# A change to a kernel

A Trainium2 kernel in raw Bass. Each change is traced through the code before it is run; then its result is given, and at the end why.

## The inputs

From the reference program:

~~~python
kernel_name = 'mk_adaln_ffn_d2_seqx_r4_6e709a'
~~~

The reference program's inputs, by name, type and shape:

~~~text
x: float32 [4, 512, 512]
fside_BxSxS_0: float32 [4, 512, 512]
cond_512: float32 [4, 128]
L0_cond_w: float32 [512]
L0_cond_u: float32 [512]
L0_ffn_router_w: float32 [512, 8]
L0_ffn_gate_w: float32 [8, 512, 512]
L0_ffn_up_w: float32 [8, 512, 512]
L0_ffn_down_w: float32 [8, 512, 512]
L0_ffn_shared_gate_w: float32 [512, 512]
L0_ffn_shared_up_w: float32 [512, 512]
L0_ffn_shared_down_w: float32 [512, 512]
L1_cond_w: float32 [512]
L1_cond_u: float32 [512]
L1_ffn_w1: float32 [2048, 512]
L1_ffn_w2: float32 [512, 2048]
~~~

## The kernel

This version passes the check below. Parts that the changes do not touch are left out, as marked.

~~~python
from contextlib import ExitStack
import concourse.bass as bass
from concourse import mybir
F32 = mybir.dt.float32
BF16 = mybir.dt.bfloat16
I32 = mybir.dt.int32
U32 = mybir.dt.uint32
ALU = mybir.AluOpType
ACT = mybir.ActivationFunctionType
AX = mybir.AxisListType
P = 128
FAR = 3.0e38
MAGIC = 12582912.0
EPS = 1e-5
TINY = 2.0 ** -60
class Steps:
    def __init__(self, eng, sem):
        self.eng, self.sem, self.base, self.n = eng, sem, 0, 0
    def mark(self, ins):
        self.n += 1
        ins.then_inc(self.sem, 1)
    def settle(self):
        self.eng.wait_ge(self.sem, self.base + self.n)
    def enter(self, i, per, first=0):
        self.start, self.per = self.base + self.n, per
        self.base, self.n = i * per + (self.start - first * per), 0
    def leave(self, count):
        assert self.n == self.per, (self.n, self.per)
        self.base, self.n = self.start + count * self.per, 0
def build(nc, x, xt, ft, cond, pvec, router, shared_w, expert_w, w1t, w2t, out, slot_rows, slot_out):
    B, KC, _, T = xt.shape
    C = KC * P
    TD = cond.shape[1]
    E = expert_w.shape[0]
    F = expert_w.shape[4]
    FF = w1t.shape[2]
    KF = F // P
    KG = FF // P
    TQ = T // P
    NT = B * TQ
    NCH = B * KC
    NS = NT + E - 1
    NU = 2 * NT
    WE = 3 * KC * F
    W = T + 1
    FIRST = 4
    STEPS_A = NT + FIRST + 1
    REST = 2
# ... lines 49 to 51 left out
    rows_v = slot_rows.rearrange("(s p) c -> s p c", p=P)
    moe_v = slot_out.rearrange("(s p) c -> s p c", p=P)
    f_v = ft.rearrange("b k p t -> (b k) p t")
    xt_v = xt.rearrange("b k p t -> (b k) p t")
    def chunk_at(z):
        if z < NCH:
            return z
        n = z - REST
        return n if NCH <= n < 2 * NCH else None
    def ytok_tiles(k):
        b, c = k // 4, k % 4
        if b == B - 1:
            return [4 * b + q for q in ((0,), (1, 2, 3), (), ())[c]]
        return [k]
    def units_of(s):
        if s < 12:
            return [s]
        if s < 14:
            return [2 * s - 12, 2 * s - 11]
        return [u for u in (2 * s - 12, 2 * s - 11) if u < NU]
    def ratios_of(s):
        return [2 * s, 2 * s + 1] if s < 2 else [s + 2] if s + 2 < NCH else []
    def w_rows(u):
        return w2t[:, u, :] if u < NT else w1t[:, (u - NT) // 4, (u - NT) % 4 * 512:((u - NT) % 4 + 1) * 512]
    with ExitStack() as ctx:
        def sb(name, shape, dt=F32):
            return ctx.enter_context(nc.sbuf_tensor(name, shape, dt))
        def sem(name):
            return ctx.enter_context(nc.semaphore(name))
        resid = sb("resid", [P, NT * C])
        ytok = sb("ytok", [P, NT * C])
        r1tok = ytok
        region = sb("region", [P, 2 * KC * T * 2])
        y0T = region[:, 0:2 * KC * T].rearrange("p (a k t) -> p a k t", a=2, k=KC)
        yslot = region[:, 0:2 * KC * T].rearrange("p (a t) -> p a t", t=T)
# ... lines 87 to 105 left out
        zero = work[:, 3, :]
# ... lines 107 to 111 left out
        rs = work[:, 8, 0:240].rearrange("p (k s) -> p k s", k=10)
        oE = work[:, 9:11, :]
        cmp3 = work[0:1, 9, 0:384].rearrange("p (a s e) -> p a s e", a=2, e=8)
# ... lines 115 to 123 left out
        iota_s = sb("iota_s", [P, 24])
# ... lines 125 to 140 left out
        tabi = sb("tabi", [1, 3, 32], I32)
# ... lines 142 to 146 left out
        half = sb("half", [P, 1])
        rowid = sb("rowid", [P, NT], U32)
        wq = sb("wq", [P, 2, 8])
        sc = sb("sc", [P, 2, 16])
        rsc = sb("rsc", [P, NT])
        rsc1 = sb("rsc1", [P, NT])
        bank = [ctx.enter_context(nc.psum_tensor(f"bank{i}", [P, 512], F32)) for i in range(8)]
        GPS = bank[0:2]
        UPS = bank[2:4]
        DPS, YPS, CPS, MPS = bank[4:8]
        XPS = MPS
        HTP = UPS[1]
# ... lines 159 to 171 left out
        s_zero = sem("s_zero")
# ... lines 173 to 208 left out
        s_pos = sem("s_pos")
        s_scat = sem("s_scat")
        s_tab = sem("s_tab")
        s_wsum = sem("s_wsum")
        s_sq = sem("s_sq")
        s_rms = sem("s_rms")
        s_wl = sem("s_wl")
        s_xe = [sem("s_xe0"), sem("s_xe1")]
        s_xetr = sem("s_xetr")
        s_xeT = sem("s_xeT")
        s_ehtr = sem("s_ehtr")
        s_ehT = sem("s_ehT")
        s_eo = sem("s_eo")
        s_oe = sem("s_oe")
        s_ost = [sem("s_ost0"), sem("s_ost1")]
        s_rtr = sem("s_rtr")
        s_rev = sem("s_rev")
        s_wr = [sem("s_wr0"), sem("s_wr1")]
        s_wrnd = sem("s_wrnd")
        s_tern = sem("s_tern")
        s_mo = [sem(f"s_mo{j}") for j in range(4)]
        s_x1 = sem("s_x1")
        s_t1 = sem("s_t1")
        s_sc1 = sem("s_sc1")
        s_rnd1 = sem("s_rnd1")
        s_q1 = sem("s_q1")
        s_q1tr = sem("s_q1tr")
        s_q1T = [sem("s_q1T0"), sem("s_q1T1")]
        s_q1Ta = sem("s_q1Ta")
        s_hh = sem("s_hh")
        s_gelu = sem("s_gelu")
        s_y1 = sem("s_y1")
        s_amax = sem("s_amax")
        s_rnd = sem("s_rnd")
# ... lines 243 to 250 left out
        N_CONST = 17
        def late(a, n):
            return wexp[:, a * 512:(a + n) * 512]
        gel = late(0, 8).rearrange("p (a f) -> p a f", a=2)
        t1 = late(8, 2).rearrange("p (a c) -> p a c", a=2)
# ... lines 256 to 261 left out
        HPS = bank[0:4]
        OPS = bank[4:6]
        QPS = bank[6][:, :].bitcast(BF16)
        def down_bank(m):
            return YPS if m >= NT - TQ and m % 2 else DPS
        def route_1(dve, st, v_):
            def one(ins):
                st.mark(ins)
                st.settle()
# ... lines 271 to 282 left out
        def route_2(dve, st, v_):
            def one(ins):
                st.mark(ins)
                st.settle()
# ... lines 287 to 291 left out
            one(v_.tensor_copy(g(0), MPS[:, 256:384].rearrange("p (t e) -> p e t", e=E)))
            one(v_.tensor_tensor_scan(rt[:, 1, :], ones[:], rt[:, 0, :], 0.0, ALU.mult, ALU.add))
            one(v_.tensor_tensor(out=rt[:, 2, :], in0=rt[:, 1, :], in1=rt[:, 0, :], op=ALU.subtract))
            one(v_.tensor_reduce(r(0), g(0), AX.X, ALU.add))
            one(v_.tensor_tensor(out=g(3), in0=r(0).unsqueeze(2).to_broadcast(e_t),
                                 in1=iota_j[:].unsqueeze(1).to_broadcast(e_t), op=ALU.is_gt))
            one(v_.tensor_reduce(r(1), g(3), AX.X, ALU.add))
            one(v_.tensor_tensor_scan(r(2), ones[:, 0:E], r(1), 0.0, ALU.mult, ALU.add))
            one(v_.tensor_tensor(out=r(3), in0=r(2), in1=r(1), op=ALU.subtract))
            one(v_.scalar_tensor_tensor(out=r(4), in0=r(3), scalar=float(P), in1=g(2)[:, :, 0],
                                        op0=ALU.mult, op1=ALU.subtract))
            one(v_.tensor_tensor(out=g(4), in0=g(2), in1=r(4).unsqueeze(2).to_broadcast(e_t), op=ALU.add))
            one(v_.tensor_tensor(out=f(1), in0=rt[:, 4, :].rearrange("p (e t) -> p t e", e=E),
                                 in1=MPS[:, 128:256].rearrange("p (t e) -> p t e", e=E), op=ALU.add))
            one(v_.tensor_tensor(out=f(3), in0=f(1), in1=f(5), op=ALU.mult))
            one(v_.tensor_reduce(r(5, NT), f(3), AX.X, ALU.add))
            v_.tensor_copy(pos[:], r(5, NT)).then_inc(s_pos, 1)
            ends = rs[0:1, 2, 0:E - 1].unsqueeze(1).to_broadcast([1, 24, E - 1])
            one(v_.tensor_tensor(out=cmp3[:, 0, :, 0:E - 1],
                                 in0=iota_s[0:1, :].unsqueeze(2).to_broadcast([1, 24, E - 1]),
                                 in1=ends, op=ALU.is_ge))
            one(v_.tensor_tensor(out=cmp3[:, 1, :, 0:E - 1], in0=cmp3[:, 0, :, 0:E - 1],
                                 in1=sign_e[0:1, 0:E - 1].unsqueeze(1).to_broadcast([1, 24, E - 1]),
                                 op=ALU.mult))
            one(v_.tensor_reduce(tabf[:, 0:2, 0:24], cmp3[:, :, :, 0:E - 1], AX.X, ALU.add))
            st.mark(v_.tensor_scalar(tabi[:, 0, 0:24], tabf[:, 0, 0:24], 48.0, 48.0, ALU.mult, ALU.add))
            st.mark(v_.tensor_scalar(tabi[:, 1, 0:24], tabf[:, 1, 0:24], float(WE), None, ALU.mult))
            st.mark(v_.tensor_scalar(tabi[:, 2, 0:E], rs[0:1, 2, 0:E], 1.0, None, ALU.add))
            st.settle()
            dve.sem_inc(s_tab, 1)
        block = ctx.enter_context(nc.Block())
        @block.sync
        def _(sp):
            def k_load(n):
                if n >= 2:
                    sp.wait_ge(s_num, n - 1)
                sp.dma_start(kT[:, n % 2], f_v[n % NCH]).then_inc(s_k[n % 2], 16)
            def x_load(n):
                if n >= 2:
                    sp.wait_ge(s_gm, n - 1)
                sp.dma_start(tx[:, n % 2], xt_v[n]).then_inc(s_x[n % 2], 16)
            k_load(0)
            sp.dma_start(par[:, :, :], pvec).then_inc(s_par, 16)
            k_load(1)
            x_load(0)
            x_load(1)
            sp.dma_start(rw[:, :, :], router).then_inc(s_rw, 16)
            for n in range(NCH + 4):
                if n >= 2:
                    k_load(n)
                if 2 <= n < NCH:
                    x_load(n)
                if n < NCH:
                    for j, w in enumerate((w_rows(NT + n), w_rows(n))):
                        if n >= 1:
                            sp.wait_ge(s_stat, 2 * (n - 1) + j + 1)
                        sp.dma_start(wstat_in[:, j], w).then_inc(s_ws[j], 16)
                if 1 <= n <= 3:
                    sp.dma_start(wsh[:, n - 1], shared_w[n - 1]).then_inc(s_wsh, 16)
                if n == 4:
                    sp.wait_ge(s_const, N_CONST)
                if 4 <= n < NCH:
                    for s in range(2 * (n - 4), 2 * (n - 4) + 2):
                        sp.dma_start(rows_v[s], zero).then_inc(s_zero, 16)
            for e in range(E):
                dst = wexp[:, (e % 2) * WE:(e % 2 + 1) * WE].rearrange("p (m k f) -> p m k f", m=3, k=KC)
                if e == 1:
                    sp.wait_ge(s_u, NT)
                if e == 2:
                    sp.wait_ge(s_tab, 1)
                if e >= 2:
                    tiles = sp.value_load(tabi[0:1, 2, e - 2:e - 1], min_val=1, max_val=NS + 1)
                    sp.wait_ge(s_eo, tiles)
                for j in range(3):
                    if e == 1 and j == 2:
                        sp.wait_ge(s_down, NT)
                    sp.dma_start(dst[:, j], expert_w[e, j]).then_inc(s_wl, 16)
                sp.wait_ge(s_wl, 48 * (e + 1))
            def turn_1(t):
                sp.wait_ge(s_q1, t + 1)
                sp.wait_ge(s_hh, 4 * (t - 1))
                sp.dma_start(q1T[:, t % 2], q1[:, t % 2], transpose=True).then_inc(s_q1T[t % 2], 16)
            def turn_2(t):
                sp.wait_ge(s_q2, 2 * t + 2)
                if t >= 2:
                    sp.wait_ge(s_out, t - 1)
                sp.dma_start(q2T[:, t % 2], q2[:, t % 2], transpose=True).then_inc(s_q2T[t % 2], 16)
            def store(t):
                sp.wait_ge(s_fin, t + 1)
                sp.dma_start(out_v[t], fin[:, t % 2]).then_inc(s_store[t % 2], 16)
            for t in range(NT):
                if t + 2 < NT:
                    turn_1(t + 2)
                if t >= 1:
                    turn_2(t - 1)
                if t >= 4:
                    store(t - 4)
            turn_2(NT - 1)
            for t in range(NT - 4, NT):
                store(t)
            for a in range(2):
                sp.wait_ge(s_store[a], 16 * NT // 2)
        @block.gpsimd
        def _(pool):
            st = Steps(pool, s_gstep)
            g = nc.gpsimd
            g.iota(rowid[:], pattern=[[P, NT]], base=0, channel_multiplier=1).then_inc(s_const, 1)
            g.memset(ident[:], 0.0).then_inc(s_const, 1)
            g.memset(ones[:], 1.0).then_inc(s_const, 1)
            g.memset(zero, 0.0).then_inc(s_const, 1)
            pool.wait_ge(s_const, 4)
            g.affine_select(out=ident[:], in_=ident[:], compare_op=ALU.not_equal, fill=1.0, base=0,
                            pattern=[[-1, P]], channel_multiplier=1).then_inc(s_const, 1)
            g.affine_select(out=upper, in_=ones[:], compare_op=ALU.is_gt, fill=0.0, base=0,
                            pattern=[[1, P]], channel_multiplier=-1).then_inc(s_const, 1)
            g.iota(iota_e[:], pattern=[[1, E]], base=-E, channel_multiplier=0,
                   allow_small_or_imprecise_dtypes=True).then_inc(s_const, 1)
            g.iota(iota_j[:], pattern=[[P, NT]], base=0, channel_multiplier=0,
                   allow_small_or_imprecise_dtypes=True).then_inc(s_const, 1)
            g.iota(iota_s[:], pattern=[[1, 24]], base=0, channel_multiplier=0,
                   allow_small_or_imprecise_dtypes=True).then_inc(s_const, 1)
            g.iota(sign_e[:], pattern=[[0, E // 2], [-2, 2]], base=1, channel_multiplier=0,
                   allow_small_or_imprecise_dtypes=True).then_inc(s_const, 1)
            g.memset(magic[:], MAGIC).then_inc(s_const, 1)
            g.memset(nmagic[:], -MAGIC).then_inc(s_const, 1)
            g.memset(half[:], 0.5).then_inc(s_const, 1)
            pool.wait_ge(s_const, 5)
            g.tensor_copy(identb[:], ident[:]).then_inc(s_const, 1)
# ... lines 420 to 423 left out
            def guards(n):
                p, l, c = n % 2, n // NCH, n % KC
                if n < NCH + 4:
                    pool.wait_ge(s_k[p], 16 * (n // 2 + 1))
                else:
                    pool.wait_ge(s_kp[p], 16 * ((n - NCH - 4) // 2 + 1))
                if n >= 2:
                    pool.wait_ge(s_den, n - 1)
                    pool.wait_ge(s_euv, n - 1)
                    pool.wait_ge(s_src, n - 1)
                g.tensor_scalar(ex[:, p, 0], kT[:, p], 30.0, -FAR, ALU.min, ALU.max).then_inc(s_grd, 1)
                g.tensor_scalar(ex[:, p, 1], kT[:, p], u30[:, l, c:c + 1], -FAR, ALU.min, ALU.max).then_inc(s_grd, 1)
            def sources(n):
                p = n % 2
                pool.wait_ge(s_src, n + 1)
                if n >= 1:
                    pool.wait_ge(s_fwd, 2 * n)
                g.tensor_tensor(out=src[:, 1], in0=src[:, 0], in1=kT[:, p], op=ALU.mult).then_inc(s_pre, 1)
            def bonus(n):
                p = n % 2
                pool.wait_ge(s_exp, n + 1)
                pool.wait_ge(s_pre, n + 1)
                g.tensor_tensor(out=kT[:, p], in0=ex[:, p, 1], in1=kT[:, p], op=ALU.mult).then_inc(s_euv, 1)
            def numerator(n):
                pool.wait_ge(s_hn, n + 1)
                pool.wait_ge(s_euv, n + 1)
                g.tensor_tensor(out=h_num, in0=h_num, in1=kT[:, n % 2], op=ALU.add).then_inc(s_num, 1)
            def gated(n):
                pool.wait_ge(s_num, n + 1)
                pool.wait_ge(s_tx, n + 1)
                g.tensor_tensor(out=h_num, in0=h_num, in1=tx[:, n % 2], op=ALU.mult).then_inc(s_gm, 1)
            def k_load(n):
                pool.wait_ge(s_num, n - 1)
                g.dma_start(kT[:, n % 2], f_v[n % NCH]).then_inc(s_kp[n % 2], 16)
            def add_x(m):
                pool.wait_ge(s_dn, m + 1)
                g.indirect_dma_start(resid[:, m * C:(m + 1) * C], None, x_rows,
                                     bass.IndirectOffsetOnAxis(ap=rowid[:, m:m + 1], axis=0),
                                     compute_op=ALU.add).then_inc(s_resid, 16)
            def unit_load(u):
                if u >= 2:
                    pool.wait_ge(s_tern, u - 1)
                else:
                    pool.wait_ge(s_gm, NCH)
                g.dma_start(wraw[:, u % 2], w_rows(u)).then_inc(s_wr[u % 2], 16)
            def scatter(t):
                pool.wait_ge(s_ytok, t + 1)
                g.indirect_dma_start(slot_rows[:, :], bass.IndirectOffsetOnAxis(ap=pos[:, t:t + 1], axis=0),
                                     ytok[:, t * C:(t + 1) * C], None).then_inc(s_scat, 16)
            pool.wait_ge(s_par, 16)
            pool.wait_ge(s_u30, 1)
# ... lines 475 to 477 left out
            for z in range(STEPS_A):
                n, k = chunk_at(z), z - FIRST
                nxt = n + 1 if n is not None and n != NCH - 1 else NCH if z == NCH else None
                if nxt is not None:
                    guards(nxt)
                    sources(nxt)
                if n is not None:
                    numerator(n)
                    if n < NCH:
                        gated(n)
                    if n + 2 >= NCH + 4:
                        k_load(n + 2)
                if nxt is not None:
                    bonus(nxt)
                if z == NCH + 1:
                    pool.wait_ge(s_zero, 16 * (NS + 1))
                    pool.wait_ge(s_pos, 1)
                    for t in range(NT):
                        scatter(t)
            for u in units_of(0):
                unit_load(u)
            for s in range(NS):
                n = chunk_at(STEPS_A + s)
                if n is not None:
                    if n + 1 < 2 * NCH:
                        guards(n + 1)
                        sources(n + 1)
                    numerator(n)
                    if n + 2 < 2 * NCH:
                        k_load(n + 2)
                    if n + 1 < 2 * NCH:
                        bonus(n + 1)
                elif s < NS - 2:
                    for m in range(2 * (s - 13), min(2 * (s - 12), NT)):
                        add_x(m)
                for u in units_of(s + 1):
                    unit_load(u)
            pool.wait_ge(s_resid, 16 * NT)
            for a in range(2):
                pool.wait_ge(s_ost[a], 16 * ((NS + 1 - a) // 2))
            for t in range(NT + 4):
                if t < NT:
                    g.indirect_dma_start(resid[:, t * C:(t + 1) * C], None, slot_out[:, :],
                                         bass.IndirectOffsetOnAxis(ap=pos[:, t:t + 1], axis=0),
                                         compute_op=ALU.add).then_inc(s_mo[t % 4], 16)
                if 3 <= t < NT + 3:
                    pool.wait_ge(s_mo[(t - 3) % 4], 16 * ((t - 3) // 4 + 1))
                    pool.sem_inc(s_x1, 1)
                if t >= 4 + 2:
                    m = t - 4
                    r = r1tok[:, m * C:(m + 1) * C]
                    pool.wait_ge(s_t1, m + 1)
                    if m == 2:
                        pool.wait_ge(s_y1, 2)
                    st.mark(g.tensor_tensor(out=t1[:, m % 2], in0=t1[:, m % 2], in1=r, op=ALU.mult))
                    st.settle()
                    g.tensor_tensor(out=r, in0=r, in1=t1[:, m % 2], op=ALU.add).then_inc(s_y1, 1)
        @block.scalar
        def _(act):
            a_ = nc.scalar.activation
            def exps(n):
                p, l, c = n % 2, n // NCH, n % KC
                act.wait_ge(s_grd, 2 * n + 1)
                a_(ex[:, p, 0], ex[:, p, 0], ACT.Exp).then_inc(s_ek, 1)
                act.wait_ge(s_grd, 2 * n + 2)
                a_(ex[:, p, 1], ex[:, p, 1], ACT.Exp, bias=par[:, 2 + l, c:c + 1]).then_inc(s_exp, 1)
            def source(n):
                l, b, c = n // NCH, n // KC % B, n % KC
                act.wait_ge(s_ek, n + 1)
                if n >= 1:
                    act.wait_ge(s_fwd, 2 * n - 1)
                a_(src[:, 0], ex[:, n % 2, 0], ACT.Copy, scale=cee[:, l * KC + c, b:b + 1]).then_inc(s_src, 1)
            def gates(n):
                p, b = n % 2, n // KC
                act.wait_ge(s_x[p], 16 * (n // 2 + 1))
                a_(tx[:, p], tx[:, p], ACT.Tanh, scale=0.5).then_inc(s_th, 1)
                act.wait_ge(s_th, n + 1)
                a_(tx[:, p], tx[:, p], ACT.Identity, scale=osh[:, b:b + 1], bias=osh[:, b:b + 1]).then_inc(s_tx, 1)
            def squares(n):
                for j in range(2):
                    act.wait_ge(s_ws[j], 16 * (n + 1))
                    a_(wstat_in[:, j], wstat_in[:, j], ACT.Square, accum_out=wstat[:, j, n:n + 1]).then_inc(s_stat, 1)
            def gate_tanh(k):
                act.wait_ge(s_g, k + 1)
                if k:
                    act.wait_ge(s_gt, k)
                a_(gtanh, GPS[k % 2][:, :], ACT.Tanh, scale=0.5).then_inc(s_tanh, 1)
            def scores(b):
                t = slice(4 * b, 4 * b + 4)
                act.wait_ge(s_top, b + 1)
                a_(score[:, t], top[:, t], ACT.Tanh, scale=0.5).then_inc(s_sct, 1)
                act.wait_ge(s_sct, b + 1)
                a_(score[:, t], score[:, t], ACT.Identity, scale=0.5, bias=half[:, 0:1]).then_inc(s_score, 1)
            def logit_copy(b):
                act.wait_ge(s_lgmm, b + 1)
                if b:
                    act.wait_ge(s_lgtr, b)
                a_(lgT, MPS[:, :], ACT.Copy).then_inc(s_lgT, 1)
            def down_copy(m):
                act.wait_ge(s_down, m + 1)
                a_(resid[:, m * C:(m + 1) * C], down_bank(m)[:, :], ACT.Copy).then_inc(s_dn, 1)
            def ytok_copy(t):
                act.wait_ge(s_ytr, t + 1)
                act.wait_ge(s_score, t // 4 + 1)
                a_(ytok[:, t * C:(t + 1) * C], YPS[:, :], ACT.Copy, scale=score[:, t:t + 1]
                   ).then_inc(s_ytok, 1)
            def xe_load(s):
                if s >= 2:
                    act.wait_ge(s_xetr, s - 1)
                act.dma_start(xe[:, s % 2], rows_v[s]).then_inc(s_xe[s % 2], 16)
            def xe_copy(s):
                act.wait_ge(s_xetr, s + 1)
                if s >= 2:
                    act.wait_ge(s_u, NT + s - 1)
                a_(xeT[:, s % 2].rearrange("p k t -> p (k t)"), XPS[:, :], ACT.Copy).then_inc(s_xeT, 1)
            def he_copy(s):
                act.wait_ge(s_ehtr, s + 1)
                if s:
                    act.wait_ge(s_eo, s + 1)
                a_(heT.rearrange("p k t -> p (k t)"), HTP[:, :], ACT.Copy).then_inc(s_ehT, 1)
            def o_copy(s):
                p = s % 2
                act.wait_ge(s_eo, s + 2)
                if s >= 2:
                    act.wait_ge(s_ost[p], 16 * (s // 2))
                a_(oE[:, p], DPS[:, :], ACT.Copy).then_inc(s_oe, 1)
                act.wait_ge(s_oe, s + 1)
                act.dma_start(moe_v[s], oE[:, p]).then_inc(s_ost[p], 16)
            def r_out(j):
                b, c = j // KC, j % KC
                act.wait_ge(s_rtr, j + 1)
                if j == 0:
                    act.wait_ge(s_scat, 16 * NT)
                a_(r1tok[:, b * TQ * C:(b + 1) * TQ * C].rearrange("p (q c) -> p q c", q=TQ)[:, :, c * P:(c + 1) * P],
                   YPS[:, :].rearrange("p (q c) -> p q c", q=TQ), ACT.Copy, scale=osh[:, b:b + 1]).then_inc(s_rev, 1)
            def ternary(u):
                a = u % 2
                act.wait_ge(s_wr[a], 16 * (u // 2 + 1))
                act.wait_ge(s_rms, 1)
                if u == NT:
                    act.wait_ge(s_rtr, NCH)
                a_(wraw[:, a], wraw[:, a], ACT.Identity, scale=wq[:, int(u < NT), 4:5], bias=magic[:, 0:1]
                   ).then_inc(s_wrnd, 1)
                act.wait_ge(s_wrnd, u + 1)
                i = u - NT
                dst = w2T[:, u, :] if u < NT else w1T[:, i // 4, i % 4 * 512:(i % 4 + 1) * 512]
                a_(dst, wraw[:, a], ACT.Sign, bias=nmagic[:, 0:1]).then_inc(s_tern, 1)
            act.dma_start(cnd, cond.unsqueeze(0).to_broadcast([P, B, TD])).then_inc(s_cnd, 16)
            act.wait_ge(s_par, 16)
            a_(ew[:], par[:, 0:2, :].rearrange("p a k -> p (a k)"), ACT.Exp).then_inc(s_tf, 1)
            act.wait_ge(s_tf, 2)
            a_(tf[:], dhalf[:], ACT.Tanh, scale=0.5).then_inc(s_tf, 1)
            a_(ew[:], ew[:], ACT.Exp, scale=-1.0).then_inc(s_tf, 1)
            act.wait_ge(s_dec, 1)
            exps(0)
# ... lines 633 to 635 left out
            for z in range(STEPS_A):
# ... lines 637 to 646 left out
                if z == NCH + 3:
                    act.wait_ge(s_scat, 16 * NT)
                    act.wait_ge(s_stat, NU)
                    xe_load(0)
                    xe_load(1)
# ... lines 652 to 665 left out
                if 0 <= k < NT and k % 4 == 0:
                    scores(k // 4)
                for t in ytok_tiles(k) if 0 <= k < NT else ():
                    ytok_copy(t)
                if z == NCH + 2:
                    act.wait_ge(s_sq, 1)
                    a_(wq[:, :, 1:2], wq[:, :, 0:1], ACT.Sqrt).then_inc(s_sq, 1)
            gate_tanh(NT)
            for s in range(NS):
                n = chunk_at(STEPS_A + s)
                if s:
                    o_copy(s - 1)
                if n is not None and n + 1 < 2 * NCH:
                    exps(n + 1)
                if s + 1 < NS:
                    gate_tanh(NT + s + 1)
                for j in ratios_of(s):
                    r_out(j)
                he_copy(s)
                if s + 2 < NS:
                    xe_copy(s + 2)
                if s + 4 < NS:
                    xe_load(s + 4)
                if n is not None and n + 1 < 2 * NCH:
                    source(n + 1)
                for u in units_of(s):
                    ternary(u)
            o_copy(NS - 1)
            def tanh_1(t):
                act.wait_ge(s_x1, t + 1)
                if t >= 2:
                    act.wait_ge(s_y1, t - 1)
                a_(t1[:, t % 2], resid[:, t * C:(t + 1) * C], ACT.Tanh, scale=0.5).then_inc(s_t1, 1)
            def gelu(t, j):
                act.wait_ge(s_hh, 4 * t + j + 1)
                if t >= 2 and j == 0:
                    act.wait_ge(s_q2, 2 * t - 2)
                a_(gel[:, t % 2, j * 512:(j + 1) * 512], HPS[j][:, :], ACT.Gelu,
                   scale=rsc1[:, t:t + 1]).then_inc(s_gelu, 1)
            def scale_2(t, h):
                a = t % 2
                act.wait_ge(s_amax, t + 1)
                a_(gel[:, a, h * 1024:(h + 1) * 1024], gel[:, a, h * 1024:(h + 1) * 1024], ACT.Identity,
                   scale=sc[:, a, 6:7], bias=magic[:, 0:1]).then_inc(s_rnd, 1)
            def scaled_1(t):
                act.wait_ge(s_sc1, t + 1)
                if t:
                    act.wait_ge(s_q1, t)
                a_(y1, r1tok[:, t * C:(t + 1) * C], ACT.Identity, scale=sc[:, t % 2, 1:2], bias=magic[:, 0:1]
                   ).then_inc(s_rnd1, 1)
            def q1T_copy(t):
                act.wait_ge(s_q1tr, t + 1)
                a_(q1T[:, t].rearrange("p k t -> p (k t)"), QPS[:, 0:512], ACT.Copy).then_inc(s_q1Ta, 1)
            tanh_1(0)
            tanh_1(1)
            scaled_1(0)
            tanh_1(2)
            scaled_1(1)
            q1T_copy(0)
            tanh_1(3)
            q1T_copy(1)
            for t in range(NT + 1):
                if t < NT:
                    gelu(t, 0)
                    gelu(t, 1)
                if t >= 1:
                    scale_2(t - 1, 0)
                if t + 2 < NT:
                    scaled_1(t + 2)
                if t < NT:
                    gelu(t, 2)
                if t >= 1:
                    scale_2(t - 1, 1)
                if t < NT:
# ... lines 740 to 743 left out
        def _(pe):
            pe.sem_inc(s_eo, 1)
            pe.wait_ge(s_const, N_CONST)
            mm, tr = nc.tensor.matmul, nc.tensor.transpose
            def four(out, src_, idt, done):
                for q in range(4):
                    last = tr(out[:, q * P:(q + 1) * P], src_(q), idt)
                last.then_inc(done, 1)
            def r_tr(j):
                pe.wait_ge(s_yq, NCH + j + 1)
                if j == 0:
                    pe.wait_ge(s_dn, NT)
                    pe.wait_ge(s_ytok, NT)
                else:
                    pe.wait_ge(s_rev, j)
                four(YPS, lambda q: yslot[:, j % 8, q * P:(q + 1) * P], ident[:], s_rtr)
            def e_in(s):
                pe.wait_ge(s_xe[s % 2], 16 * (s // 2 + 1))
                if s >= 1:
                    pe.wait_ge(s_xeT, s)
                else:
                    pe.wait_ge(s_pos, 1)
                four(XPS, lambda q: xe[:, s % 2, q * P:(q + 1) * P], ident[:], s_xetr)
            def down(m):
                pe.wait_ge(s_h, 4 * (m // 4 + 1))
                before = m - 1 if m > NT - TQ else m
                if before > 0:
                    pe.wait_ge(s_dn, before)
                if m == NT - TQ + 1:
                    pe.wait_ge(s_ytok, NT)
                for j in range(KF):
                    last = mm(down_bank(m)[:, :], shT[:, m // 4 % 2, j, m % 4 * P:(m % 4 + 1) * P], wsh[:, 2, j, :],
                              start=j == 0, stop=j == KF - 1)
                last.then_inc(s_down, 1)
            def logits(b):
                if b == 0:
                    pe.wait_ge(s_rw, 16)
                else:
                    pe.wait_ge(s_lg, b)
                for j in range(KC):
                    last = mm(MPS[32 * j:32 * j + 32, :], rw[:, j, :], y0T[:, b % 2, j, :], start=True, stop=True)
                last.then_inc(s_lgmm, 1)
            def logit_rows(b):
                pe.wait_ge(s_lgT, b + 1)
                for q in range(TQ):
                    last = mm(MPS[:, q * E:(q + 1) * E], lgT[:, q * P:(q + 1) * P], sel[:], start=True, stop=True)
                last.then_inc(s_lgtr, 1)
            def y_tr(tiles):
                for t in tiles:
                    if t >= 1:
                        pe.wait_ge(s_ytok, t)
                    four(YPS, lambda j: y0T[:, t // 4 % 2, j, t % 4 * P:(t % 4 + 1) * P], ident[:], s_ytr)
# ... lines 796 to 839 left out
            def e_product(m_, ps, done, at, s):
                for k in range(KC):
                    last = mm(ps[:, :], xeT[:, s % 2, k, :], wexp[:, bass.ds(at + (m_ * KC + k) * F, F)],
                              start=k == 0, stop=k == KC - 1)
                last.then_inc(done, 1)
            def e_weights(s):
                return pe.value_load(tabi[0:1, 1, s:s + 1], min_val=0, max_val=WE)
            def e_gate(s):
                loads = pe.value_load(tabi[0:1, 0, s:s + 1], min_val=48, max_val=48 * E)
                at = e_weights(s)
                pe.wait_ge(s_wl, loads)
                pe.wait_ge(s_xeT, s + 1)
                pe.wait_ge(s_gt, NT + s - 1)
                e_product(0, GPS[s % 2], s_g, at, s)
            def e_up(s):
                at = e_weights(s)
                pe.wait_ge(s_h, NT + s)
                e_product(1, UPS[0], s_u, at, s)
            def e_h(s):
                pe.wait_ge(s_h, NT + s + 1)
                pe.wait_ge(s_ehT, s) if s else pe.wait_ge(s_ytok, NT)
                four(HTP, lambda q: hE[s % 2][:, q * P:(q + 1) * P], ident[:], s_ehtr)
            def e_down(s):
                at = e_weights(s)
                pe.wait_ge(s_ehT, s + 1)
                pe.wait_ge(s_oe, s) if s else pe.wait_ge(s_dn, NT)
                for j in range(KF):
                    last = mm(DPS[:, :], heT[:, j, :], wexp[:, bass.ds(at + (2 * KC + j) * F, F)],
                              start=j == 0, stop=j == KF - 1)
                last.then_inc(s_eo, 1)
# ... lines 870 to 872 left out
            for s in range(NS):
# ... lines 874 to 878 left out
                if s + 2 < NS:
                    e_in(s + 2)
                if s + 1 < NS:
                    e_up(s + 1)
                e_down(s)
            def q1_tr(t):
                pe.wait_ge(s_q1, t + 1)
                if t:
                    pe.wait_ge(s_q1Ta, t)
                four(QPS, lambda q: q1[:, t, q * P:(q + 1) * P], identb[:], s_q1tr)
            def hidden(t, j):
                if t < 2:
                    pe.wait_ge(s_q1Ta, t + 1)
                else:
                    pe.wait_ge(s_q1T[t % 2], 16 * (t // 2))
                if t:
                    pe.wait_ge(s_gelu, 4 * (t - 1) + j + 1)
                for k in range(KC):
                    last = mm(HPS[j][:, :], q1T[:, t % 2, k, :], w1T[:, k, j * 512:(j + 1) * 512],
                              start=k == 0, stop=k == KC - 1)
                last.then_inc(s_hh, 1)
            def result(t):
                pe.wait_ge(s_q2T[t % 2], 16 * (t // 2 + 1))
                if t >= 2:
                    pe.wait_ge(s_fin, t - 1)
                for g in range(KG):
                    last = mm(OPS[t % 2][:, :], q2T[:, t % 2, g, :], w2T[:, g, :], start=g == 0, stop=g == KG - 1)
                last.then_inc(s_out, 1)
            pe.wait_ge(s_tern, NU)
            q1_tr(0)
            q1_tr(1)
            for t in range(NT + 3):
                if t < NT:
                    for j in range(4):
                        hidden(t, j)
                if t >= 3:
                    result(t - 3)
        @block.vector
        def _(dve):
            st = Steps(dve, s_vstep)
            v_ = nc.vector
            def small(ins):
                st.mark(ins)
                st.settle()
            def scans(n):
                c = n // NCH * KC + n % KC
                b = n // KC % B
                d = decp[:, c, b:b + 1]
                dve.wait_ge(s_src, n + 1)
                if n >= 1:
                    dve.wait_ge(s_hd, n)
                    dve.wait_ge(s_hn, n)
                v_.tensor_tensor_scan(fwd[:, 0, 0:T], d.to_broadcast([P, T]), src[:, 0], 0.0,
                                      ALU.mult, ALU.add).then_inc(s_fwd, 1)
                dve.wait_ge(s_pre, n + 1)
                v_.tensor_tensor_scan(fwd[:, 1, 0:T], d.to_broadcast([P, T]), src[:, 1], 0.0,
                                      ALU.mult, ALU.add).then_inc(s_fwd, 1)
                dve.wait_ge(s_fwd, 2 * n + 2)
                small(v_.tensor_scalar(fwd[:, :, T:W], fwd[:, :, T - 1:T], dpc[:, c, b:b + 1], None, ALU.mult))
                if n >= 1:
                    dve.wait_ge(s_yq, n)
# ... lines 940 to 946 left out
            def invert(n):
                dve.wait_ge(s_den, n + 1)
                v_.reciprocal(h_den, h_den).then_inc(s_rec, 1)
            def quotient(n):
# ... lines 951 to 964 left out
                out_ = yslot[:, n % 8, :]
                v_.scalar_tensor_tensor(out=out_, in0=h_den, scalar=1e8, in1=h_num, op0=ALU.min, op1=ALU.mult
                                        ).then_inc(s_yq, 1)
            def gate_t(k):
                dve.wait_ge(s_tanh, k + 1)
                if k:
                    dve.wait_ge(s_h, k)
                v_.scalar_tensor_tensor(out=gt1, in0=gtanh, scalar=1.0, in1=GPS[k % 2][:, :],
                                        op0=ALU.add, op1=ALU.mult).then_inc(s_gt, 1)
            def hidden(k):
                b, c, s = k // 4, k % 4, k - NT
                dve.wait_ge(s_gt, k + 1)
                dve.wait_ge(s_u, k + 1)
                if s < 0:
                    dst = shT[:, b % 2, c, :]
                    if b >= 2:
                        dve.wait_ge(s_down, 4 * (b - 1))
                else:
                    dst = hE[s % 2]
                    if s >= 2:
                        dve.wait_ge(s_ehtr, s - 1)
                    else:
                        dve.wait_ge(s_zero, 16 * (NS + 1))
                v_.scalar_tensor_tensor(out=dst, in0=gt1, scalar=0.5, in1=UPS[k % 2 if s < 0 else 0][:, :],
                                        op0=ALU.mult, op1=ALU.mult).then_inc(s_h, 1)
            def logits(b):
                t = slice(4 * b, 4 * b + 4)
                dve.wait_ge(s_lgtr, b + 1)
                v_.tensor_copy(lg[:, t, :].rearrange("p t e -> p (t e)"), MPS[:, 0:TQ * E]
                               ).then_inc(s_lg, 1)
                dve.wait_ge(s_lg, b + 1)
                v_.tensor_reduce(top[:, t], lg[:, t, :], AX.X, ALU.max).then_inc(s_top, 1)
            dve.wait_ge(s_par, 16)
            v_.tensor_scalar(u30[:, :, :], par[:, 2:4, :], -1.0, 30.0, ALU.mult, ALU.add).then_inc(s_u30, 1)
            dve.wait_ge(s_cnd, 16)
            v_.tensor_reduce(dhalf[:], cnd, AX.X, ALU.add).then_inc(s_tf, 1)
            dve.wait_ge(s_tf, 4)
            st.mark(v_.tensor_scalar(osh[:], tf[:], 0.05, 0.45, ALU.mult, ALU.add))
            small(v_.tensor_scalar(dhalf[:], tf[:], 0.25, 0.75, ALU.mult, ALU.add))
            lb = [P, 2 * KC, B]
            small(v_.tensor_tensor(out=dec[:, :, :], in0=ew[:].unsqueeze(2).to_broadcast(lb),
                                   in1=dhalf[:].unsqueeze(1).to_broadcast(lb), op=ALU.mult))
            small(v_.tensor_scalar(om[:, :, :], dec[:, :, :], -1.0, 1.0, ALU.mult, ALU.add))
            small(v_.scalar_tensor_tensor(out=cee[:, :, :], in0=dec[:, :, :], scalar=1.0, in1=om[:, :, :],
                                          op0=ALU.add, op1=ALU.mult))
            small(v_.tensor_scalar(cee[:, :, :], cee[:, :, :], TINY, None, ALU.max))
            st.mark(v_.tensor_copy(decp, dec[:, :, :]))
            small(v_.reciprocal(om[:, :, :], cee[:, :, :]))
            dve.sem_inc(s_dec, 1)
            small(v_.tensor_tensor(out=dpc[:, :, :], in0=om[:, :, :], in1=dec[:, :, :], op=ALU.mult))
            for z in range(STEPS_A):
# ... lines 1016 to 1028 left out
                if z == NCH:
                    dve.wait_ge(s_stat, NU)
                    v_.tensor_reduce(wsum[:], wstat[:, :, :], AX.X, ALU.add).then_inc(s_wsum, 1)
                    route_1(dve, st, v_)
                    route_2(dve, st, v_)
# ... lines 1034 to 1037 left out
                if z == NCH + 3:
# ... lines 1039 to 1045 left out
                    small(v_.reciprocal(w(5), w(4)))
                    v_.tensor_scalar(w(6), w(5), 1.0 / 127.0, None, ALU.mult).then_inc(s_rms, 1)
            gate_t(NT)
            hidden(NT)
# ... lines 1050 to 1061 left out
            S = lambda a, j: sc[:, a, j:j + 1]
            def scale_1(t):
                a = t % 2
                y = r1tok[:, t * C:(t + 1) * C]
                dve.wait_ge(s_y1, t + 1)
                small(v_.tensor_reduce(S(a, 0), y, AX.X, ALU.max, apply_absolute_value=True))
                small(v_.tensor_scalar(S(a, 0), S(a, 0), EPS, 1.0 / 127.0, ALU.max, ALU.mult))
                small(v_.reciprocal(S(a, 1), S(a, 0)))
                v_.tensor_scalar(rsc1[:, t:t + 1], S(a, 0), wq[:, 0, 5:6], None, ALU.mult).then_inc(s_sc1, 1)
            def round_1(t):
                a = t % 2
                dve.wait_ge(s_rnd1, t + 1)
                if t == 2 or t == 3:
                    dve.wait_ge(s_q1tr, t - 1)
                elif t >= 4:
                    dve.wait_ge(s_q1T[a], 16 * (t // 2 - 1))
                v_.tensor_scalar(q1[:, a], y1, MAGIC, 127.0, ALU.subtract, ALU.min).then_inc(s_q1, 1)
            def largest(t, h):
                a = t % 2
                dve.wait_ge(s_gelu, 4 * t + 2 * h + 2)
                st.mark(v_.tensor_reduce(S(a, 8 + h), gel[:, a, h * 1024:(h + 1) * 1024], AX.X, ALU.max,
                                         apply_absolute_value=True))
            def scale_of(t):
                a = t % 2
                st.settle()
                small(v_.tensor_tensor(out=S(a, 5), in0=S(a, 8), in1=S(a, 9), op=ALU.max))
                small(v_.tensor_scalar(S(a, 5), S(a, 5), EPS, 1.0 / 127.0, ALU.max, ALU.mult))
                st.mark(v_.tensor_scalar(rsc[:, t:t + 1], S(a, 5), wq[:, 1, 5:6], None, ALU.mult))
                v_.reciprocal(S(a, 6), S(a, 5)).then_inc(s_amax, 1)
            def round_2(t, h):
                a = t % 2
                dve.wait_ge(s_rnd, 2 * t + h + 1)
                if t >= 2:
                    dve.wait_ge(s_q2T[a], 16 * (t // 2))
                v_.tensor_scalar(q2[:, a, h * 1024:(h + 1) * 1024], gel[:, a, h * 1024:(h + 1) * 1024],
                                 MAGIC, 127.0, ALU.subtract, ALU.min).then_inc(s_q2, 1)
            def finish(t):
                a = t % 2
                dve.wait_ge(s_out, t + 1)
                if t >= 2:
                    dve.wait_ge(s_store[a], 16 * (t // 2))
                v_.scalar_tensor_tensor(out=fin[:, a], in0=OPS[a][:, :], scalar=rsc[:, t:t + 1],
                                        in1=resid[:, t * C:(t + 1) * C], op0=ALU.mult, op1=ALU.add
                                        ).then_inc(s_fin, 1)
            dve.wait_ge(s_eo, NS + 1)
            for t in range(2):
                r = r1tok[:, t * C:(t + 1) * C]
                dve.wait_ge(s_t1, t + 1)
                v_.scalar_tensor_tensor(out=r, in0=t1[:, t], scalar=1.0, in1=r, op0=ALU.add, op1=ALU.mult
                                        ).then_inc(s_y1, 1)
                scale_1(t)
                round_1(t)
            for t in range(NT + 4):
                if t + 2 < NT:
                    scale_1(t + 2)
                if t < NT:
                    largest(t, 0)
                if 1 <= t <= NT:
                    round_2(t - 1, 0)
                if t + 2 < NT:
                    round_1(t + 2)
                if t >= 4:
                    finish(t - 4)
                if 1 <= t <= NT:
                    round_2(t - 1, 1)
                if t < NT:
                    largest(t, 1)
                    scale_of(t)
_INS = ['x', 'fside_BxSxS_0', 'cond_512', 'L0_cond_w', 'L0_cond_u', 'L0_ffn_router_w', 'L0_ffn_gate_w',
        'L0_ffn_up_w', 'L0_ffn_down_w', 'L0_ffn_shared_gate_w', 'L0_ffn_shared_up_w', 'L0_ffn_shared_down_w',
        'L1_cond_w', 'L1_cond_u', 'L1_ffn_w1', 'L1_ffn_w2']
def kernel(**inputs):
# ... lines 1134 to 1140 left out
    B, T, C = x.shape
    def rows(a):
        a = a.reshape(a.shape[:-2] + (a.shape[-2] // 128, 128, a.shape[-1]))
        return _np.moveaxis(a, -2, -3)
    def channels(a):
        return a.transpose(0, 2, 1).reshape(B, C // 128, 128, T)
# ... lines 1147 to 1159 left out
    for name, a in laid.items():
        a = _np.ascontiguousarray(a)
        arrays[f"in_{name}_dram"] = a
        args.append(nc.dram_tensor(f"in_{name}_dram", a.shape, _mybir.dt.from_np(a.dtype), kind="ExternalInput").ap())
    f32 = _mybir.dt.float32
    args.append(nc.dram_tensor("out_0_dram", x.shape, f32, kind="ExternalOutput").ap())
    slots = B * T + 128 * router.shape[1]
    args.append(nc.dram_tensor("slot_rows", (slots, C), f32, kind="Internal").ap())
    args.append(nc.dram_tensor("slot_out", (slots - 128, C), f32, kind="Internal").ap())
# ... lines 1169 to 1172 left out
~~~

## The check

Each version is built for the chip and then run in the instruction-level simulator with its race detector on. The run must end, and the outputs must be finite and agree with the reference within bounds. A version can fail by a data race, a semaphore race, a deadlock, NaN or inf, wrong values, a read of memory that it has not written, or a refusal by the build. The simulator fills memory that was never written with NaN and refuses most reads of bytes that still belong to an earlier tile. The race detector takes semaphore waits and drains, with what follows from them, as order. Queue order serves between TensorE's matmuls and transposes, except in the row-tile case below; on another engine it does not order a compute instruction's write after an earlier compute instruction's read, whatever the distance. It also counts as data races, when nothing orders them, two engines on one PSUM bank and 32-partition quadrant, reads included; two matmuls from different row tiles of one tiling mode into one bank and quadrant; and two Pool instructions in which different Q7 cores both read or both write the same 16 partitions, the cores being counted from each operand's start partition. A wait on an engine's compute instruction covers its earlier compute instructions. Most reads of SBUF or PSUM bytes last written under another tensor's name are refused, padding included.

## Change 1, to the kernel above

~~~diff
--- before.py
+++ after.py
@@ -64,11 +64,9 @@
             return [4 * b + q for q in ((0,), (1, 2, 3), (), ())[c]]
         return [k]
     def units_of(s):
-        if s < 12:
-            return [s]
-        if s < 14:
-            return [2 * s - 12, 2 * s - 11]
-        return [u for u in (2 * s - 12, 2 * s - 11) if u < NU]
+        if s < 8:
+            return [2 * s, 2 * s + 1]
+        return list(range(4 * (s - 10), 4 * (s - 9))) if 14 <= s < 18 else []
     def ratios_of(s):
         return [2 * s, 2 * s + 1] if s < 2 else [s + 2] if s + 2 < NCH else []
     def w_rows(u):
@@ -221,6 +219,7 @@
         s_eo = sem("s_eo")
         s_oe = sem("s_oe")
         s_ost = [sem("s_ost0"), sem("s_ost1")]
+        s_filled = sem("s_filled")
         s_rtr = sem("s_rtr")
         s_rev = sem("s_rev")
         s_wr = [sem("s_wr0"), sem("s_wr1")]
@@ -317,7 +316,12 @@
             st.mark(v_.tensor_scalar(tabi[:, 0, 0:24], tabf[:, 0, 0:24], 48.0, 48.0, ALU.mult, ALU.add))
             st.mark(v_.tensor_scalar(tabi[:, 1, 0:24], tabf[:, 1, 0:24], float(WE), None, ALU.mult))
             st.mark(v_.tensor_scalar(tabi[:, 2, 0:E], rs[0:1, 2, 0:E], 1.0, None, ALU.add))
+            rc = cmp3[:, 0, 0:3, :].rearrange("p s e -> p (s e)").rearrange("p (a s) -> p a s", a=2)
             st.settle()
+            one(v_.tensor_tensor(out=rc, in0=iota_s[0:1, 0:24].rearrange("p (s a) -> p a s", a=2),
+                                 in1=rs[0:1, 2, E - 1:E].unsqueeze(2).to_broadcast([1, 2, 12]), op=ALU.is_lt))
+            one(v_.tensor_reduce(rs[0:1, 6, 0:2], rc, AX.X, ALU.add))
+            one(v_.tensor_scalar(tabi[:, 2, E:E + 2], rs[0:1, 6, 0:2], 16.0, None, ALU.mult))
             dve.sem_inc(s_tab, 1)
         block = ctx.enter_context(nc.Block())
         @block.sync
@@ -367,6 +371,9 @@
                         sp.wait_ge(s_down, NT)
                     sp.dma_start(dst[:, j], expert_w[e, j]).then_inc(s_wl, 16)
                 sp.wait_ge(s_wl, 48 * (e + 1))
+            for a in range(2):
+                sp.wait_ge(s_ost[a], sp.value_load(tabi[0:1, 2, E + a:E + a + 1], min_val=16, max_val=16 * 12))
+            sp.sem_inc(s_filled, 1)
             def turn_1(t):
                 sp.wait_ge(s_q1, t + 1)
                 sp.wait_ge(s_hh, 4 * (t - 1))
@@ -508,30 +515,28 @@
                     if n + 1 < 2 * NCH:
                         bonus(n + 1)
                 elif s < NS - 2:
-                    for m in range(2 * (s - 13), min(2 * (s - 12), NT)):
+                    for m in range(4 * (s - 13), min(4 * (s - 12), NT)):
                         add_x(m)
                 for u in units_of(s + 1):
                     unit_load(u)
             pool.wait_ge(s_resid, 16 * NT)
-            for a in range(2):
-                pool.wait_ge(s_ost[a], 16 * ((NS + 1 - a) // 2))
-            for t in range(NT + 4):
+            pool.wait_ge(s_filled, 1)
+            for t in range(NT + 3):
                 if t < NT:
                     g.indirect_dma_start(resid[:, t * C:(t + 1) * C], None, slot_out[:, :],
                                          bass.IndirectOffsetOnAxis(ap=pos[:, t:t + 1], axis=0),
                                          compute_op=ALU.add).then_inc(s_mo[t % 4], 16)
-                if 3 <= t < NT + 3:
+                if t >= 3:
                     pool.wait_ge(s_mo[(t - 3) % 4], 16 * ((t - 3) // 4 + 1))
                     pool.sem_inc(s_x1, 1)
-                if t >= 4 + 2:
-                    m = t - 4
-                    r = r1tok[:, m * C:(m + 1) * C]
-                    pool.wait_ge(s_t1, m + 1)
-                    if m == 2:
-                        pool.wait_ge(s_y1, 2)
-                    st.mark(g.tensor_tensor(out=t1[:, m % 2], in0=t1[:, m % 2], in1=r, op=ALU.mult))
-                    st.settle()
-                    g.tensor_tensor(out=r, in0=r, in1=t1[:, m % 2], op=ALU.add).then_inc(s_y1, 1)
+            for m in range(2, NT):
+                r = r1tok[:, m * C:(m + 1) * C]
+                pool.wait_ge(s_t1, m + 1)
+                if m == 2:
+                    pool.wait_ge(s_y1, 2)
+                st.mark(g.tensor_tensor(out=t1[:, m % 2], in0=t1[:, m % 2], in1=r, op=ALU.mult))
+                st.settle()
+                g.tensor_tensor(out=r, in0=r, in1=t1[:, m % 2], op=ALU.add).then_inc(s_y1, 1)
         @block.scalar
         def _(act):
             a_ = nc.scalar.activation
@@ -690,6 +695,7 @@
                     source(n + 1)
                 for u in units_of(s):
                     ternary(u)
+            a_(sc[:, 0, 15:16], half[:], ACT.Gelu)
             o_copy(NS - 1)
             def tanh_1(t):
                 act.wait_ge(s_x1, t + 1)
@@ -720,8 +726,8 @@
             tanh_1(1)
             scaled_1(0)
             tanh_1(2)
+            q1T_copy(0)
             scaled_1(1)
-            q1T_copy(0)
             tanh_1(3)
             q1T_copy(1)
             for t in range(NT + 1):
@@ -905,9 +911,9 @@
                     last = mm(OPS[t % 2][:, :], q2T[:, t % 2, g, :], w2T[:, g, :], start=g == 0, stop=g == KG - 1)
                 last.then_inc(s_out, 1)
             pe.wait_ge(s_tern, NU)
-            q1_tr(0)
-            q1_tr(1)
             for t in range(NT + 3):
+                if t < 2:
+                    q1_tr(t)
                 if t < NT:
                     for j in range(4):
                         hidden(t, j)
@@ -1109,8 +1115,11 @@
                 dve.wait_ge(s_t1, t + 1)
                 v_.scalar_tensor_tensor(out=r, in0=t1[:, t], scalar=1.0, in1=r, op0=ALU.add, op1=ALU.mult
                                         ).then_inc(s_y1, 1)
-                scale_1(t)
-                round_1(t)
+                if t == 0:
+                    scale_1(0)
+            round_1(0)
+            scale_1(1)
+            round_1(1)
             for t in range(NT + 4):
                 if t + 2 < NT:
                     scale_1(t + 2)
~~~

### Trace

1. The diff in order.
 - `units_of`: a new schedule for the wraw loads and ternary units.
 - `s_filled`: one new semaphore.
 - `route_2`: `rc` (a view in cmp3), `rs[0:1, 6, 0:2]` and `tabi[:, 2, E:E+2]`, all before `s_tab`.
 - SP: two register-valued waits on `s_ost`, then an increment of `s_filled`.
 - Pool: `add_x` four at a time; the full `s_ost` waits become `s_filled`; the gather loop is split from the `r1tok` arithmetic.
 - ACT: a Gelu into `sc[:, 0, 15:16]`; `q1T_copy(0)` ahead of `scaled_1(1)`.
 - PE: `q1_tr(1)` moves after `hidden(0, *)`.
 - DVE: `round_1(0)` moves after the second s_y1 increment.

2. Sizes. The old `units_of` ends at unit 31 at s=21, so NU=32, NT=16, NCH=16 and B=4. With E=8, NS=23 and STEPS_A=21. The new schedule gives s=0: 0,1; s=7: 14,15; s=8 to 13: none; s=14: 16 to 19; s=17: 28 to 31. Each of the 32 units appears once, in rising order, so `wait_ge(s_tern, NU)` can be met.

3. Can unit loads and ternaries wait in a circle? Pool at s=0 ends with unit_load(2), which needs s_tern>=1, and unit_load(3), which needs >=2. Both come from ACT's s=0 ternaries, whose data was loaded before the loop. ACT at s=0 needs only guards that Pool issued earlier in that step. A middle trip: Pool at s=13 runs add_x(0..3), then unit_load(16) (s_tern>=15) and 17 (>=16), already met. unit_load(18) needs >=17, which is ternary(16) in ACT's s=14. The ACT work before it (o_copy(13), gate_tanh, he_copy, xe_copy, xe_load) does not wait for Pool, because `chunk_at(21+s)` is None from s=13. The last, unit_load(31), needs s_tern>=30, from ternary(29) in ACT's s=17. No cycle.

4. Are wraw and w1T free when written? wraw slot a is reloaded after s_tern>=u-1, which covers both reads of unit u-2. Ternary(16) keeps `wait_ge(s_rtr, NCH)`. The last r_out(15) is at s=13, before it on ACT. The definition of w2T is left out; units 12 to 15 now write it at s=6 and 7 instead of 12 and 13. No printed line gives w2T a guard by unit, and the printed code shows no conflict.

5. `add_x`: s=13 gives m 0..3, s=16 gives 12..15, and s=17 to 20 give empty ranges. That makes 16 DMAs, matching `s_resid, 16 * NT`. Each writes its own resid columns after s_dn>=m+1.

6. Is the new count right? `rs[0:1, 2, 7]` is the inclusive tile total, between 16 and 23. The iota view `(s a) -> a s` holds 2s+a over [1,2,12]. Total 23 gives counts 12 and 11; total 16 gives 8 and 8; total 20 gives 10 and 10. Times 16 this is 128 to 192, inside min_val and max_val. The tabi row has 32 columns, and 8+2 fits.

7. Hazards among those ops. rc overwrites the first 24 floats of cmp3[:,0]. Their readers, the multiply and the tabf reduce, were each settled by `one`. All 24 floats are written before the reduce. Row 6 of rs is disjoint from row 5, which the pos copy reads. The new ops each mark and settle before `sem_inc(s_tab, 1)`. They are fp32 SBUF operands on partition 0, with an int32 output like the lines above. oE shares bytes with cmp3, but its first write follows expert work whose tabi use follows routing; the printed PE lines do not show the s_tab wait, and the new ops finish before that increment anyway.

8. SP's waits. SP passed `s_tab` at e==2, so tabi is ready. Can different stores satisfy an `s_ost` wait? o_copy(s) waits `s_ost[p] >= 16*(s//2)` before its store, so one store per semaphore is in flight, and each multiple of 16 belongs to exactly one tile. No ambiguity. The stores do not need SP after its last expert load, so no cycle.

9. Gathers may now run while stores of tiles at or past the total are outstanding. Do they overlap? With total 20, tiles 0 to 19 are covered by 160 on each semaphore, and tiles 20 to 22 occupy rows 2560 and up. Each pos lies inside its expert's tiles, below 128*total, so the rows read are disjoint and written. Could `slot_out[:, :]` count as the whole tensor? The 16 scatters into `slot_rows[:, :]` have no wait between them and pass. The Trainium skill's DMA page says nothing orders DMAs across engines, so whole-tensor accounting would have flagged those writes. Actual rows appear to be compared.

10. What did the full s_ost wait also protect? The late buffers over wexp. ACT has `o_copy(NS - 1)`, needing s_eo>=24, before tanh_1(0). DVE has `wait_ge(s_eo, NS + 1)`. Expert loads are covered by SP's s_wl wait before s_filled, then s_x1 and s_t1. oE might still be read by the last stores; gel and t1 are in wexp, and six late views are unprinted. y1, q1, q1T, q2, q2T and fin need 13 blocks of 512 floats beside the 10 used, within wexp's 24. Nothing printed puts them in work.

11. Pool split. t runs 0 to 18 and s_x1 reaches 16. Gather 4 reuses s_mo[0] after gather 0 was waited at t=3. Arithmetic m=2 needs s_t1>=3 and s_y1>=2. tanh_1(4) needs s_y1>=3, from m=2. The gathers wait on nothing in the later phase, so the old interleaving is not needed.

12. Late ordering. DVE: s_y1=1, s_sc1=1, s_y1=2, round_1(0) with s_rnd1>=1, then scale_1(1) and round_1(1). ACT: tanh 0, 1, scaled_1(0), tanh 2 (s_y1>=1), q1T_copy(0), which needs PE q1_tr(0), which needs s_q1>=1. Then scaled_1(1) needs s_sc1>=2 and s_q1>=1. DVE reaches both without ACT's copy. y1 is overwritten only after round_1(0).

13. PE: hidden(0,j) waits s_q1Ta>=1 and no gelu, then q1_tr(1) waits s_q1>=2 and s_q1Ta>=1. q1T_copy(1) follows, then gelu(0,0). hidden(1,0) waits s_q1Ta>=2 and s_gelu>=1. No cycle. Banks 0 to 3 were last read by ACT and DVE before s_q1Ta=1, so no bank conflict. turn_1(2) needs s_hh>=4, after hidden(0) read q1T[:,0]; round_1(2) needs s_q1tr>=1 and round_1(3) >=2.

14. The added Gelu reads half, already used by scores, and writes column 15 of sc. S uses columns up to 9, so nobody shares those bytes, and the value is finite.

15. Forecast. The riskiest new access is the gather beside outstanding tail stores. It is closed by the register-valued `sp.wait_ge(s_ost[a], ...)` for used tiles and by disjoint rows for the others. What remains is the unseen w2T placement and how the detector treats indirect reads. A pass is expected.

Verdict before the run: it passes the check (chance of passing: 82 in 100).

### Result

The version failed with a semaphore race.

~~~text
SemaphoreRace: The program ends on core 0 but no engine of the core is ordered after these semaphore increments. Wait for each on core 0 before the program ends (a plain Pool drain also waits for Pool's own DMAs):
  semaphore $168 s_ost0: Activation (I-2429) (incremented it to 192)
  semaphore $169 s_ost1: Activation (I-2420) (incremented it to 176)
~~~

## Trying a fix

The message names two increments with nothing ordered after them when the program ends: `s_ost0` reaching 192 and `s_ost1` reaching 176. With NS=23, `o_copy(s)` stores twelve even tiles and eleven odd ones, so these are the stores of tiles 22 and 21. ACT's own waits in `o_copy` stop at 176 and 160. The change removed Pool's `pool.wait_ge(s_ost[a], 16 * ((NS + 1 - a) // 2))`, the only waits for the full counts. SP's `value_load` waits cover just the used tiles; a total of 20 gives 160 on each. A repair can wait for 192 and 176 somewhere. Restoring Pool's waits before the gathers would undo the early start. SP's closing loop, after the last output stores, keeps it and already waits per parity. `s_filled`, the other new semaphore, is consumed by Pool.

~~~diff
--- before.py
+++ after.py
@@ -399,4 +399,5 @@
             for a in range(2):
                 sp.wait_ge(s_store[a], 16 * NT // 2)
+                sp.wait_ge(s_ost[a], 16 * ((NS + 1 - a) // 2))
         @block.gpsimd
         def _(pool):
~~~

The added waits ask for 12 and 11 stores, exactly 192 and 176, so both named increments have an engine ordered after them. Each later store on a semaphore follows a wait for the earlier ones, so the shorter register-valued waits stay sound. ACT issues all stores without needing SP's closing loop, so no circle arises. What remains is another fault that this message hid; that seems unlikely. Chance of passing: 88 in 100.

The patched version passed the check.

The run confirms that the last SP waits remove the semaphore race and that no other fault, such as a race between gathers and tail stores, shows behind it; the patched version was not run on a chip. The patch cures the fault and keeps the early gathers. It gives up only SP's freedom to finish before the unused tiles' stores. Pool could hold the same waits after its gathers; that place was not tried. One phrase before the run is wrong: `s_filled` is the only new semaphore, since `s_ost0` and `s_ost1` were there before the change.

## Why change 1 failed

The rule comes from the message: some engine must be ordered after each DMA increment before the program ends. Before the change, Pool's full-count wait ahead of the gathers gave that order.

Chip harm is unclear. The unused tiles' rows are not gathered, and much work follows the stores, so they would likely have landed, but nothing in the failing version guarantees it. Not run on a chip.

The trace in hindsight. Step 10 went wrong. It asks "What did the full s_ost wait also protect?" and then considers only buffers such as oE and the late views. It assumed that a removed wait matters only through memory reused later, and never asked which wait still covers the final increments.

Step 8 had the pieces: it quotes `s_ost[p] >= 16*(s//2)`, which stops one store short. Step 9 even lets tiles 20 to 22 stay outstanding at a total of 20. Following those stores to the last SP lines, which in the failing version wait only on `s_store`, would have shown the gap.

Step 15 repeats the omission by closing the tail stores with disjoint rows, which answers a data race only. Step 9's reading of how the detector treats indirect accesses is an inference. The pass of the patched version, where the gathers still need not wait for the unused tiles' stores, agrees with it but does not prove it. Step 10's "13 blocks" rests on buffer shapes and dtypes that are not printed. The counts in steps 2, 5, 6 and 11 hold.

To carry over. When a wait on a semaphore that DMAs increment is removed, or replaced by a smaller or data-dependent count, find what still orders some engine after the last DMA increments of that semaphore before the program ends, even if no one reads the stored data.
